# A change to a kernel

A Trainium2 kernel in raw Bass. Each change is traced through the code before it is run; then its result is given, and at the end why.

## The inputs

From the reference program:

~~~python
kernel_name = 'mk_macaron_d1_jaxref_r4_6ff480'
_drawn_inputs = setup_inputs
def setup_inputs(seed: int=0):
    np.random.seed(seed)
    _w = jnp.asarray
    def _L0_attn_setup():
        import jax, jax.numpy as jnp
        import numpy as np
        B, L, D_INNER, D_STATE, DT_RANK = (4, 256, 512, 16, 128)
        key = jax.random.key(seed)
        ks = jax.random.split(key, 4)
        x = jax.random.normal(ks[0], (B, L, D_INNER), dtype=jnp.float32)
        W_x = jax.random.normal(ks[1], (DT_RANK + 2 * D_STATE, D_INNER), dtype=jnp.float32) * 0.02
        W_dt = jax.random.uniform(ks[2], (D_INNER, DT_RANK), dtype=jnp.float32, minval=-0.1, maxval=0.1)
        b_dt = jax.random.normal(ks[3], (D_INNER,), dtype=jnp.float32) * 0.02
        A_log = jnp.log(jnp.tile(jnp.arange(1, D_STATE + 1, dtype=jnp.float32)[None, :], (D_INNER, 1)))
        D_param = jnp.ones((D_INNER,), dtype=jnp.float32)
        return {'x': x, 'W_x': W_x, 'W_dt': W_dt, 'b_dt': b_dt, 'A_log': A_log, 'D_param': D_param}
    _L0_attn_in = _L0_attn_setup()
    def _L0_ffn_setup():
        import jax, jax.numpy as jnp
        import numpy as np
        EPS = 1e-08
        def _quantize(w):
            gamma = jnp.mean(jnp.abs(w))
            return jnp.clip(jnp.round(w / (gamma + EPS)), -1.0, 1.0)
        def _bitlinear(x, w):
            return jnp.matmul(x, _quantize(w).T)
        key = jax.random.key(seed)
        k1, k2, k3, k4 = jax.random.split(key, 4)
        d, h = (512, 1408)
        x = jax.random.normal(k1, (4, 512, d), dtype=jnp.float32)
        w1 = jax.random.normal(k2, (h, d), dtype=jnp.float32)
        w2 = jax.random.normal(k3, (h, d), dtype=jnp.float32)
        w3 = jax.random.normal(k4, (d, h), dtype=jnp.float32)
        return {'x': x, 'w1': w1, 'w2': w2, 'w3': w3}
    _L0_ffn_in = _L0_ffn_setup()
    _d = {'L0_attn_x': _L0_attn_in['x'], 'L0_attn_W_x': _L0_attn_in['W_x'], 'L0_attn_W_dt': _L0_attn_in['W_dt'], 'L0_attn_b_dt': _L0_attn_in['b_dt'], 'L0_attn_A_log': _L0_attn_in['A_log'], 'L0_attn_D_param': _L0_attn_in['D_param'], 'L0_ffn_w1': _L0_ffn_in['w1'], 'L0_ffn_w2': _L0_ffn_in['w2'], 'L0_ffn_w3': _L0_ffn_in['w3']}
    _x0 = _d['L0_attn_x']
    _d['L0_attn_x'] = jax.random.normal(jax.random.fold_in(jax.random.key(seed), 1), (1, 2048, 512), dtype=_x0.dtype)
    del _x0
    return _d
def setup_inputs(seed=0):
    import zlib
    import numpy as np
    out = dict(_drawn_inputs(seed))
    spreads = {'L0_attn_D_param': (1.0, 0.6)}
    factors = {'L0_attn_W_x': 8.0, 'L0_attn_W_dt': 8.0, 'L0_attn_b_dt': 34.483, 'L0_attn_A_log': 8.0}
    for name, (base, spread) in spreads.items():
        noise = np.random.default_rng([zlib.crc32(name.encode()), seed]).standard_normal(out[name].shape)
        drawn = base * np.exp(spread * noise) if base else spread * noise
        out[name] = jnp.asarray(drawn.astype(out[name].dtype))
    for name, factor in factors.items():
        out[name] = (out[name] * factor).astype(out[name].dtype)
    return out
~~~

## The kernel

This version passes the check below. Parts that the changes do not touch are left out, as marked.

~~~python
from contextlib import ExitStack
import concourse.bass as bass
from concourse import mybir
F32 = mybir.dt.float32
F16 = mybir.dt.float16
BF16 = mybir.dt.bfloat16
ALU = mybir.AluOpType
ACT = mybir.ActivationFunctionType
P = 128
T, D, H = 2048, 512, 1408
NS, RANK = 16, 128
KD, KH = D // P, H // P
TC = 256
NC = T // TC
BC = 2 * NS
BC3 = 3 * BC
LN_EPS, Q_EPS = 1e-5, 1e-8
X_SCALE = 32.0
HID_SCALE = 2 * X_SCALE
def macaron(nc, xT, w_xT, w_dtT, b_dt, a_log, d_param, w1T, w2T, w3T, outT):
    ctx = ExitStack()
    with ctx:
        ctx.enter_context(nc.allow_non_contiguous_dma(reason="small per-channel parameters"))
        def sb(name, shape, dt=F32):
            return ctx.enter_context(nc.sbuf_tensor(name, shape, dt))
        def pb(name, shape):
            return ctx.enter_context(nc.psum_tensor(name, shape, F32))
        def sem(name):
            return ctx.enter_context(nc.semaphore(name))
# ... lines 30 to 34 left out
        h_all = shared[:, 0:NS * KD * TC].rearrange("p (n k t) -> p n k t", n=NS, k=KD)
# ... lines 36 to 41 left out
        mean_w = sb("mean_w", [P, P])
# ... lines 43 to 48 left out
        x_in = sb("x_in", [P, KD, TC])
        x1 = sb("x1", [P, KD, TC])
        x1d = sb("x1d", [P, 2, KD, TC])
        xln = sb("xln", [P, KD, TC])
        x2 = sb("x2", [P, KD, TC])
        centred = sb("centred", [P, KD, TC])
        square = sb("square", [P, KD, TC])
# ... lines 56 to 72 left out
        decay = [pb(f"decay{i}", [P, 2, TC]) for i in range(2)]
        bc_row = [pb(f"bc_row{i}", [P, 2, TC]) for i in range(2)]
        up = [pb(f"up{i}", [P, 2, TC]) for i in range(2)]
        stat = pb("stat", [P, 2, TC])
# ... lines 77 to 79 left out
        x_loaded = sem("x_loaded")
# ... lines 81 to 87 left out
        ln_square = [sem(f"ln{i}_square") for i in range(3)]
# ... lines 89 to 91 left out
        ln_out = [sem(f"ln{i}_out") for i in range(3)]
        ln_hi = [sem("ffn1_in_hi"), None, sem("ffn2_in_hi")]
        ln_lo = [sem("ffn1_in_lo"), None, sem("ffn2_in_lo")]
        up_done, tanh_done, hid_done = sem("up_done"), sem("tanh_done"), sem("hid_done")
        hi_done, lo_done = sem("hid_hi_done"), sem("hid_lo_done")
        down_done, down_read = sem("down_done"), sem("down_read")
        xz_done, dt_raw_done, bc_step = sem("xz_done"), sem("dt_raw_done"), sem("bc_step")
        z_done, z_read = sem("z_done"), sem("z_read")
        sp_exp, sp_w, sp_ln, sp_pool = sem("sp_exp"), sem("sp_w"), sem("sp_ln"), sem("sp_pool")
        u_done, x1d_done = sem("u_done"), sem("x1d_done")
        bc_done, decay_done = sem("bc_row_done"), sem("decay_done")
        dbx_done, scan_done = sem("dbx_done"), sem("scan_done")
        prod_done, y_done, x2_done = sem("prod_done"), sem("y_done"), sem("x2_done")
        def ffn1_pass(chunk):
            return chunk if isinstance(chunk, int) and chunk < 2 else 2 * (chunk - 1)
        def ffn2_pass(chunk):
            return chunk + NC if isinstance(chunk, int) and chunk >= NC - 2 else 2 * chunk + 3
        UP1 = {0: [0, 1, 2], 1: [3, 4], 2: [5, 6], 3: [7, 8], 4: [9, 10]}
        DOWN1 = {5: [0], 6: [1]}
        UP2 = {7: [0, 1], 8: [2, 3], 9: [4, 5], 10: [6, 7], 11: [8, 9], 12: [10]}
        DOWN2 = {13: [0], 14: [1]}
        def first(c):
            return isinstance(c, int) and c == 0
        def last(c):
            return isinstance(c, int) and c == NC - 1
        def before_last(c):
            return isinstance(c, int) and c == NC - 2
        def scan_all(engine, scan_chunk):
            scan_chunk(0, 0)
            with engine.Fori(0, (NC - 4) // 2) as i:
                for j in range(2):
                    scan_chunk(2 * i + 1 + j, (1 + j) % 2)
            for c in range(NC - 3, NC):
                scan_chunk(c, c % 2)
        def slot3(h):
            return h % 3
        def bcast(row):
            return row.unsqueeze(1).to_broadcast([P, KD, TC])
# ... lines 130 to 136 left out
            def load_x(c, tok):
                nc.sync.dma_start(x_in[:, :, :], x_v[:, :, tok]).then_inc(x_loaded, 16)
            def load_w(m):
                n_tiles = KD if m < 2 else KH
                width = H if m < 2 else D
                raw = w_raw[m].rearrange("p (k h) -> p k h", k=n_tiles)
                cuts = [n_tiles * q // KD for q in range(KD + 1)]
                for q in range(KD):
                    nc.sync.dma_start(raw[:, cuts[q]:cuts[q + 1], :],
                                      w_v[m][:, cuts[q]:cuts[q + 1], :]).then_inc(w_loaded[m][q], 16)
# ... lines 147 to 159 left out
            def scan_chunk(c, par):
                if not last(c) and not (isinstance(c, int) and c + 2 >= NC):
                    sp.wait_ge(down_read, 2 * ffn1_pass(c + 1) + 2)
                    load_x(c + 2, tokens(c + 2))
                if not first(c):
                    sp.wait_ge(down_read, 2 * ffn2_pass(c - 1) + 2)
                    store(c - 1)
            def tokens(c):
                return slice(c * TC, (c + 1) * TC) if isinstance(c, int) else bass.ds(c * TC, TC)
            def store(c):
                nc.sync.dma_start(out_v[:, :, tokens(c)], x2[:, :, :]).then_inc(x2_free, 16)
# ... lines 171 to 179 left out
        def _(pe):
            def mm(out, lhsT, rhs, start, stop):
                return nc.tensor.matmul(out, lhsT, rhs, start=start, stop=stop)
            def ln_mean_of(i, count, src):
                for k in range(KD):
                    ins = mm(stat[:, 0, :], mean_w[:, :], src[:, k, :], k == 0, k == KD - 1)
                ins.then_inc(ln_mean[i], 1)
            def ln_var_of(i, count):
                pe.wait_ge(ln_square[i], count)
                for k in range(KD):
                    ins = mm(stat[:, 1, :], mean_w[:, :], square[:, k, :], k == 0, k == KD - 1)
                ins.then_inc(ln_var[i], 1)
            def ffn_up(f, odd, which, h):
                unit = KH * f + h
                bank = up[(odd + h) % 2]
                if not (isinstance(f, int) and unit < 2):
                    pe.wait_ge(hid_done, unit - 1)
                for j, q in enumerate((q1, q2)):
                    n = 0
                    for k in range(KD):
                        for part in (x_hi, x_lo):
                            ins = mm(bank[:, j, :], q[:, k, h * P:(h + 1) * P], part[:, which, k, :], n == 0, n == 2 * KD - 1)
                            n += 1
                ins.then_inc(up_done, 1)
            def ffn_down(f, pair):
                if not (isinstance(f, int) and f == 0 and pair == 0):
                    pe.wait_ge(down_read, 2 * f + pair)
                pe.wait_ge(hi_done, KH * f + KH)
                pe.wait_ge(lo_done, KH * f + KH)
                for j in range(2):
                    m = 2 * pair + j
                    n = 0
                    for h in range(KH):
                        for part in (hid_hi, hid_lo):
                            ins = mm(down[:, j, :], q3[:, h, m * P:(m + 1) * P], part[:, h, :], n == 0, n == 2 * KH - 1)
                            n += 1
                ins.then_inc(down_done, 1)
            def project_xz(c):
                pe.wait_ge(ln_out[1], c + 1)
                for k in range(KD):
                    mm(stat[:, 0, :], wx[:, k, :], xln[:, k, :], k == 0, k == KD - 1)
                pe.wait_ge(ln_std[1], c + 1)
                for k in range(KD):
                    ins = mm(stat[0:BC3, 1, :], wbc[:, k, :], xln[:, k, :], k == 0, k == KD - 1)
                ins.then_inc(xz_done, 1)
            def project_dt(c, pair):
                pe.wait_ge(dt_raw_done, c + 1)
                pe.wait_ge(bc_step, 5 * c + 2)
                if pair == 1:
                    pe.wait_ge(z_read, KD * c + 2)
                for j in range(2):
                    m = 2 * pair + j
                    ins = mm(stat[:, j, :], wdt[:, m * P:(m + 1) * P], dt_raw[:, :], True, True)
                ins.then_inc(z_done, 1)
            def spread(bank, j, row, par):
                return mm(bc_row[bank][:, j, :], sel[:, row:row + 1].to_broadcast([BC3, P]), bc_parts[:, par, :], True, True)
            def rows(c, s, par):
                g = NS * c + s
                if s == NS - 1 and not last(c):
                    pe.wait_ge(bc_step, 5 * c + 10)
                if not (isinstance(g, int) and g < 1):
                    pe.wait_ge(dbx_done, g)
                if not (isinstance(g, int) and g < 3):
                    pe.wait_ge(prod_done, g - 2)
                if s < NS - 1:
                    ins = spread(s % 2, 0, s + 1, par)
                elif not last(c):
                    ins = spread(s % 2, 0, 0, 1 - par)
                if s > 0:
                    ins = spread(s % 2, 1, NS + s - 1, par)
                elif not first(c):
                    ins = spread(s % 2, 1, 2 * NS - 1, 1 - par)
                ins.then_inc(bc_done, 1)
# ... lines 253 to 282 left out
            rows(0, 0, 0)
            pe.wait_ge(x_loaded, 32)
            pe.wait_ge(z_read, KD)
            ln_mean_of(0, 2, x_in)
            ln_var_of(0, 2)
            def scan_chunk(c, par):
                odd1 = 1 if first(c) else 0
                odd2 = 0 if last(c) else 1
                for s in range(NS):
                    if s < NS - 1:
                        rows(c, s + 1, par)
                    elif not last(c):
                        rows(c + 1, 0, 1 - par)
                    if not last(c):
                        if s == 0:
                            pe.wait_ge(ln_hi[0], c + 2)
                            pe.wait_ge(ln_lo[0], c + 2)
                        for h in UP1.get(s, ()):
                            ffn_up(ffn1_pass(c + 1), odd1, 0, h)
                        for pair in DOWN1.get(s, ()):
                            ffn_down(ffn1_pass(c + 1), pair)
                        if s == 7:
                            pe.wait_ge(down_read, 2 * ffn1_pass(c + 1) + 2)
                            if first(c):
                                pe.wait_ge(ln_std[0], 2)
                            else:
                                pe.wait_ge(ln_std[2], c)
                            ln_mean_of(1, c + 2, x1)
                        if s == 8:
                            ln_var_of(1, c + 2)
                        if s == 10:
                            project_xz(c + 1)
                            project_dt(c + 1, 0)
                        if s == 11:
                            project_dt(c + 1, 1)
                        if not before_last(c):
                            if s == 12:
                                pe.wait_ge(x_loaded, 16 * (c + 3))
                                pe.wait_ge(z_read, KD * (c + 2))
                                ln_mean_of(0, c + 3, x_in)
                            if s == 13:
                                ln_var_of(0, c + 3)
                    if not first(c):
                        if s == 1:
                            pe.wait_ge(x2_done, c)
                            if not last(c):
                                pe.wait_ge(ln_std[0], c + 2)
                            else:
                                pe.wait_ge(z_read, KD * NC)
                            ln_mean_of(2, c, x2)
                        if s == 3:
                            ln_var_of(2, c)
                        if s == 7:
                            pe.wait_ge(ln_hi[2], c)
                            pe.wait_ge(ln_lo[2], c)
                        for h in UP2.get(s, ()):
                            ffn_up(ffn2_pass(c - 1), odd2, 1, h)
                        for pair in DOWN2.get(s, ()):
                            ffn_down(ffn2_pass(c - 1), pair)
            scan_all(pe, scan_chunk)
            pe.wait_ge(dbx_done, NS * NC)
            pe.wait_ge(prod_done, NS * NC - 2)
            spread(0, 1, 2 * NS - 1, (NC - 1) % 2).then_inc(bc_done, 1)
            pe.wait_ge(x2_done, NC)
            ln_mean_of(2, NC, x2)
            ln_var_of(2, NC)
# ... lines 349 to 355 left out
        def _(act):
            def ln_square_of(i, count):
                act.wait_ge(ln_centred[i], count)
                nc.scalar.activation(square[:, :, :], centred[:, :, :], ACT.Square).then_inc(ln_square[i], 1)
            def ln_std_of(i, count):
                act.wait_ge(ln_var[i], count)
                s = 1.0 if i == 1 else 1.0 / X_SCALE
                e = 0 if i == 1 else 1
                nc.scalar.activation(std[:, :], stat[:, 1, :], ACT.Sqrt, scale=s * s,
                                     bias=zero_eps[:, e:e + 1]).then_inc(ln_std[i], 1)
            def ln_hi_of(i, count, f):
                act.wait_ge(ln_out[i], count)
                if f is not None:
                    act.wait_ge(up_done, KH * f + KH)
                which = 0 if i == 0 else 1
                nc.scalar.activation(x_hi[:, which, :, :], centred[:, :, :], ACT.Copy).then_inc(ln_hi[i], 1)
            def gate(f, odd, h):
                unit = KH * f + h
                act.wait_ge(up_done, unit + 1)
                nc.scalar.activation(tanh[:, (odd + h) % 2, :], up[(odd + h) % 2][:, 0, :], ACT.Tanh,
                                     scale=0.5 / X_SCALE).then_inc(tanh_done, 1)
            def hidden_hi(f, odd, h):
                unit = KH * f + h
                act.wait_ge(hid_done, unit + 1)
                if h == 0 and not (isinstance(f, int) and f == 0):
                    act.wait_ge(down_done, 2 * f)
                nc.scalar.activation(hid_hi[:, h, :], hid[:, slot3(h), :], ACT.Copy).then_inc(hi_done, 1)
            def read_dt_raw(c):
                act.wait_ge(xz_done, c + 1)
                nc.scalar.activation(dt_raw[:, :], stat[:, 0, :], ACT.Copy).then_inc(dt_raw_done, 1)
            def read_z(c, m, par):
                act.wait_ge(z_done, 2 * c + m // 2 + 1)
                nc.scalar.activation(sp_e[:, m, :], stat[:, m % 2, :], ACT.Abs, bias=bdt[:, m:m + 1])
                nc.scalar.activation(dt[:, par, m, :], stat[:, m % 2, :], ACT.Relu,
                                     bias=bdt[:, m:m + 1]).then_inc(z_read, 1)
            def softplus_logs(c):
                act.wait_ge(z_read, KD * (c + 1))
                nc.scalar.activation(sp_e[:, :, :], sp_e[:, :, :], ACT.Exp, scale=-1.0).then_inc(sp_exp, 1)
                act.wait_ge(sp_exp, c + 1)
                act.wait_ge(x1d_done, KD * (c + 1))
                nc.scalar.activation(sp_l[:, :, :], sp_e[:, :, :], ACT.Ln, bias=one[:, 0:1]).then_inc(sp_ln, 1)
            def decays(c, n, par):
                g = NS * c + n
                if n == 0:
                    act.wait_ge(u_done, c + 1)
                for k in range(KD):
                    if k % 2 == 0 and not (isinstance(g, int) and g == 0):
                        act.wait_ge(scan_done, KD * (g - 1) + k + 2)
                    ins = nc.scalar.activation(decay[k // 2][:, k % 2, :], dt[:, par, k, :], ACT.Exp,
                                               scale=a_neg[:, k, n:n + 1])
                    if k % 2:
                        ins.then_inc(decay_done, 1)
            one = ones
            act.wait_ge(consts_ready, 3)
            ln_square_of(0, 1)
            ln_std_of(0, 1)
# ... lines 412 to 421 left out
            act.wait_ge(params_loaded, 16 * 8)
            nc.scalar.activation(a_neg[:, :, :], a_neg[:, :, :], ACT.Exp).then_inc(a_exp, 1)
            act.wait_ge(a_exp, 1)
            nc.scalar.activation(a_neg[:, :, :], a_neg[:, :, :], ACT.Copy, scale=-1.0).then_inc(a_ready, 1)
            act.wait_ge(a_ready, 1)
            for h in range(KH):
                gate(0, 0, h)
                if h:
                    hidden_hi(0, 0, h - 1)
            hidden_hi(0, 0, KH - 1)
            ln_square_of(1, 1)
            ln_std_of(1, 1)
            read_dt_raw(0)
            for m in range(KD):
                read_z(0, m, 0)
            softplus_logs(0)
            decays(0, 0, 0)
            act.wait_ge(sp_pool, 3)
            ln_square_of(0, 2)
            ln_std_of(0, 2)
            ln_hi_of(0, 2, 0)
            def scan_chunk(c, par):
                odd1 = 1 if first(c) else 0
                odd2 = 0 if last(c) else 1
                f1 = None if last(c) else ffn1_pass(c + 1)
                f2 = None if first(c) else ffn2_pass(c - 1)
                for s in range(NS):
                    if s < NS - 1:
                        decays(c, s + 1, par)
                    elif not last(c):
                        decays(c + 1, 0, 1 - par)
                    if not last(c):
                        for h in UP1.get(s, ()):
                            gate(f1, odd1, h)
                            if h:
                                hidden_hi(f1, odd1, h - 1)
                        if s == 4:
                            hidden_hi(f1, odd1, KH - 1)
                        if s == 8:
                            ln_square_of(1, c + 2)
                        if s == 9:
                            ln_std_of(1, c + 2)
                        if s == 10:
                            read_dt_raw(c + 1)
                            read_z(c + 1, 0, 1 - par)
                            read_z(c + 1, 1, 1 - par)
                        if s == 11:
                            read_z(c + 1, 2, 1 - par)
                            read_z(c + 1, 3, 1 - par)
                            softplus_logs(c + 1)
                        if not before_last(c):
                            if s == 13:
                                act.wait_ge(sp_pool, 3 * (c + 2))
                                ln_square_of(0, c + 3)
                            if s == 14:
                                ln_std_of(0, c + 3)
                            if s == 15:
                                ln_hi_of(0, c + 3, ffn1_pass(c + 1))
                    if not first(c):
                        if s == 2:
                            ln_square_of(2, c)
                        if s == 3:
                            ln_std_of(2, c)
                        if s == 5:
                            prev = None if isinstance(c, int) and c == 1 else ffn2_pass(c - 2)
                            ln_hi_of(2, c, prev)
                        for h in UP2.get(s, ()):
                            gate(f2, odd2, h)
                            if h:
                                hidden_hi(f2, odd2, h - 1)
                        if s == 12:
                            hidden_hi(f2, odd2, KH - 1)
            scan_all(act, scan_chunk)
            ln_square_of(2, NC)
            ln_std_of(2, NC)
            ln_hi_of(2, NC, ffn2_pass(NC - 2))
            for h in range(KH):
                gate(ffn2_pass(NC - 1), 1, h)
                if h:
                    hidden_hi(ffn2_pass(NC - 1), 1, h - 1)
            hidden_hi(ffn2_pass(NC - 1), 1, KH - 1)
        @block.vector
        def _(dve):
            def centre(i, count, src):
                dve.wait_ge(ln_mean[i], count)
                nc.vector.tensor_tensor(centred[:, :, :], src[:, :, :], bcast(stat[:, 0, :]),
                                        ALU.subtract).then_inc(ln_centred[i], 1)
            def normalise(i, count, out):
                dve.wait_ge(ln_std[i], count)
                nc.vector.reciprocal(rstd[:, :], std[:, :]).then_inc(ln_rstd[i], 1)
                dve.wait_ge(ln_rstd[i], count)
                nc.vector.tensor_tensor(out[:, :, :], centred[:, :, :], bcast(rstd[:, :]), ALU.mult).then_inc(ln_out[i], 1)
            def hidden(f, odd, h):
                unit = KH * f + h
                dve.wait_ge(tanh_done, unit + 1)
                if not (isinstance(f, int) and unit < 3):
                    dve.wait_ge(hi_done, unit - (1 if h < 2 else 2))
                    dve.wait_ge(lo_done, unit - (1 if h < 2 else 2))
                nc.vector.scalar_tensor_tensor(out=hid[:, slot3(h), :], in0=tanh[:, (odd + h) % 2, :], scalar=1.0,
                                               in1=up[(odd + h) % 2][:, 1, :], op0=ALU.add, op1=ALU.mult).then_inc(hid_done, 1)
            def residual(f, pair, dst, src):
                dve.wait_ge(down_done, 2 * f + pair + 1)
                two = slice(2 * pair, 2 * pair + 2)
                nc.vector.scalar_tensor_tensor(out=dst[:, two, :], in0=down[:, :, :], scalar=0.5 / HID_SCALE,
                                               in1=src[:, two, :], op0=ALU.mult, op1=ALU.add).then_inc(down_read, 1)
# ... lines 527 to 540 left out
            def add_d(c, par, m):
                if m == 0 and not (isinstance(c, int) and c < 2):
                    dve.wait_ge(x2_done, c - 1)
                ins = nc.vector.scalar_tensor_tensor(out=x1d[:, par, m, :], in0=xln[:, m, :], scalar=dpar[:, m:m + 1],
                                                     in1=x1[:, m, :], op0=ALU.mult, op1=ALU.add)
                ins.then_inc(x1d_done, 1)
            def softplus_w(c):
                dve.wait_ge(sp_exp, c + 1)
                nc.vector.tensor_scalar(sp_t[:, :, :], sp_e[:, :, :], 1.0, -1.0, ALU.add, ALU.add).then_inc(sp_w, 1)
            def times_b(c, n, par):
                g = NS * c + n
                if n == 0:
                    dve.wait_ge(u_done, c + 1)
                dve.wait_ge(bc_done, g + 1)
                if not (isinstance(g, int) and g < 2):
                    dve.wait_ge(scan_done, KD * (g - 1))
                nc.vector.tensor_tensor(dbx[:, n % 2, :, :], u[:, par, :, :], bcast(bc_row[(n + 1) % 2][:, 0, :]),
                                        ALU.mult).then_inc(dbx_done, 1)
            def scans(c, n):
                g = NS * c + n
                dve.wait_ge(dbx_done, g + 1)
                for k in range(KD):
                    if k % 2 == 0:
                        dve.wait_ge(decay_done, 2 * g + k // 2 + 1)
                    state = 0.0 if first(c) else h_all[:, n, k, TC - 1:TC]
                    nc.vector.tensor_tensor_scan(out=h_all[:, n, k, :], data0=decay[k // 2][:, k % 2, :],
                                                 data1=dbx[:, n % 2, k, :], initial=state,
                                                 op0=ALU.mult, op1=ALU.add).then_inc(scan_done, 1)
            def times_c(c, n, par):
                g = NS * c + n
                dve.wait_ge(scan_done, KD * (g + 1))
                dve.wait_ge(bc_done, g + 3)
                if n == 0:
                    out = y[:, par, :, :]
                    if not (isinstance(c, int) and c < 2):
                        dve.wait_ge(y_done, (NS - 1) * (c - 1) + 1)
                else:
                    out = prod[:, n % 2, :, :]
                    if not (isinstance(g, int) and g < 3):
                        dve.wait_ge(y_done, (NS - 1) * c + max(n - 2, 0))
                nc.vector.tensor_tensor(out, h_all[:, n, :, :], bcast(bc_row[(n + 1) % 2][:, 1, :]), ALU.mult).then_inc(prod_done, 1)
# ... lines 582 to 609 left out
            times_b(0, 0, 0)
            dve.wait_ge(sp_pool, 3)
            centre(0, 2, x_in)
            normalise(0, 2, centred)
            def scan_chunk(c, par):
                odd1 = 1 if first(c) else 0
                odd2 = 0 if last(c) else 1
                f1 = None if last(c) else ffn1_pass(c + 1)
                f2 = None if first(c) else ffn2_pass(c - 1)
                for s in range(NS):
                    scans(c, s)
                    if s < NS - 1:
                        times_b(c, s + 1, par)
                    elif not last(c):
                        times_b(c + 1, 0, 1 - par)
                    if s > 0:
                        times_c(c, s - 1, par)
                    elif not first(c):
                        times_c(c - 1, NS - 1, 1 - par)
                    if not last(c):
                        for h in UP1.get(s, ()):
                            hidden(f1, odd1, h)
                        for pair in DOWN1.get(s - 1, ()):
                            residual(f1, pair, x1, x_in)
                        if s == 8:
                            centre(1, c + 2, x1)
                        if s == 9:
                            normalise(1, c + 2, xln)
                        if s == 10:
                            split_bc(c + 1, 1 - par)
                        if s == 11:
                            for m in range(KD):
                                add_d(c + 1, 1 - par, m)
                            softplus_w(c + 1)
                        if not before_last(c):
                            if s == 12:
                                dve.wait_ge(sp_pool, 3 * (c + 2))
                                centre(0, c + 3, x_in)
                            if s == 14:
                                normalise(0, c + 3, centred)
                    if not first(c):
                        if s == 2:
                            centre(2, c, x2)
                        if s == 4:
                            normalise(2, c, centred)
                        for h in UP2.get(s, ()):
                            hidden(f2, odd2, h)
                        if s - 1 in DOWN2:
                            for pair in DOWN2[s - 1]:
                                residual(f2, pair, x2, x2)
# ... lines 660 to 668 left out
        def _(pool):
            def ln_lo_of(i, count, f):
                pool.wait_ge(ln_hi[i], count)
                which = 0 if i == 0 else 1
                nc.gpsimd.tensor_tensor(x_lo[:, which, :, :], centred[:, :, :], x_hi[:, which, :, :],
                                        ALU.subtract).then_inc(ln_lo[i], 1)
            def hidden_lo(f, h):
                unit = KH * f + h
                pool.wait_ge(hi_done, unit + 1)
                nc.gpsimd.tensor_tensor(hid_lo[:, h, :], hid[:, slot3(h), :], hid_hi[:, h, :], ALU.subtract).then_inc(lo_done, 1)
            def softplus(c, par):
                pool.wait_ge(sp_w, c + 1)
                nc.gpsimd.tensor_tensor(sp_t[:, :, :], sp_e[:, :, :], sp_t[:, :, :], ALU.subtract).then_inc(sp_pool, 1)
                pool.wait_ge(sp_pool, 3 * c + 1)
                pool.wait_ge(sp_ln, c + 1)
                nc.gpsimd.tensor_tensor(sp_t[:, :, :], sp_l[:, :, :], sp_t[:, :, :], ALU.add).then_inc(sp_pool, 1)
                pool.wait_ge(sp_pool, 3 * c + 2)
                nc.gpsimd.tensor_tensor(dt[:, par, :, :], dt[:, par, :, :], sp_t[:, :, :], ALU.add).then_inc(sp_pool, 1)
                pool.wait_ge(sp_pool, 3 * c + 3)
                nc.gpsimd.tensor_tensor(u[:, par, :, :], dt[:, par, :, :], xln[:, :, :], ALU.mult).then_inc(u_done, 1)
            def add_y(c, n, par):
                g = NS * c + n
                pool.wait_ge(prod_done, g + 1)
                if n > 1:
                    pool.wait_ge(y_done, (NS - 1) * c + n - 1)
                nc.gpsimd.tensor_tensor(y[:, par, :, :], y[:, par, :, :], prod[:, n % 2, :, :], ALU.add).then_inc(y_done, 1)
            def make_x2(c, par):
                pool.wait_ge(y_done, (NS - 1) * (c + 1))
                pool.wait_ge(x1d_done, KD * (c + 1))
                pool.wait_ge(x2_free, 16 * (c + 1))
                nc.gpsimd.tensor_tensor(x2[:, :, :], x1d[:, par, :, :], y[:, par, :, :], ALU.add).then_inc(x2_done, 1)
            nc.gpsimd.memset(x2[:, 0, 0:1], 0.0).then_inc(x2_free, 16)
            nc.gpsimd.memset(sel[:, :], 0.0).then_inc(sel_zeroed, 1)
            pool.wait_ge(sel_zeroed, 1)
            for r in range(3):
                nc.gpsimd.affine_select(out=sel[:, :], in_=sel[:, :], compare_op=ALU.not_equal, fill=1.0,
                                        base=-r * BC, pattern=[[-1, BC]], channel_multiplier=1).then_inc(sel_step, 1)
                pool.wait_ge(sel_step, r + 1)
            ln_lo_of(0, 1, None)
            for h in range(KH):
                hidden_lo(0, h)
            softplus(0, 0)
            ln_lo_of(0, 2, 0)
            def scan_chunk(c, par):
                f1 = None if last(c) else ffn1_pass(c + 1)
                f2 = None if first(c) else ffn2_pass(c - 1)
                for s in range(NS):
                    if s == 1 and not first(c):
                        make_x2(c - 1, 1 - par)
                    if s == 0 and not first(c):
                        add_y(c - 1, NS - 1, 1 - par)
                    if s >= 2:
                        add_y(c, s - 1, par)
                    if not last(c):
                        for h in UP1.get(s, ()):
                            hidden_lo(f1, h)
                        if s == 12:
                            softplus(c + 1, 1 - par)
                        if s == 15 and not before_last(c):
                            ln_lo_of(0, c + 3, None)
                    if not first(c):
                        if s == 5:
                            ln_lo_of(2, c, None)
                        for h in UP2.get(s, ()):
                            hidden_lo(f2, h)
            scan_all(pool, scan_chunk)
            add_y(NC - 1, NS - 1, (NC - 1) % 2)
            make_x2(NC - 1, (NC - 1) % 2)
# ... lines 737 to 739 left out
def kernel(L0_attn_x, L0_attn_W_x, L0_attn_W_dt, L0_attn_b_dt, L0_attn_A_log, L0_attn_D_param,
# ... lines 741 to 744 left out
    def laid(a):
        return np.ascontiguousarray(a)
# ... lines 747 to 758 left out
    args = [nc.dram_tensor(name, a.shape, mybir.dt.from_np(a.dtype), kind="ExternalInput").ap()
            for name, a in arrays.items()]
    out = nc.dram_tensor("outT", (D, T), F32, kind="ExternalOutput").ap()
# ... lines 762 to 765 left out
~~~

## The check

Each version is built for the chip and then run in the instruction-level simulator with its race detector on. The run must end, and the outputs must be finite and agree with the reference within bounds. A version can fail by a data race, a semaphore race, a deadlock, NaN or inf, wrong values, a read of memory that it has not written, or a refusal by the build. The simulator fills memory that was never written with NaN and refuses most reads of bytes that still belong to an earlier tile.

## Change 1, to the kernel above

~~~diff
--- before.py
+++ after.py
@@ -92,6 +92,8 @@
         ln_out = [sem(f"ln{i}_out") for i in range(3)]
         ln_hi = [sem("ffn1_in_hi"), None, sem("ffn2_in_hi")]
         ln_lo = [sem("ffn1_in_lo"), None, sem("ffn2_in_lo")]
+        fold_x = [sem(f"ln{i}_fold_x") for i in range(3)]
+        fold_sq = [sem(f"ln{i}_fold_sq") for i in range(3)]
         up_done, tanh_done, hid_done = sem("up_done"), sem("tanh_done"), sem("hid_done")
         hi_done, lo_done = sem("hid_hi_done"), sem("hid_lo_done")
         down_done, down_read = sem("down_done"), sem("down_read")
@@ -106,10 +108,17 @@
             return chunk if isinstance(chunk, int) and chunk < 2 else 2 * (chunk - 1)
         def ffn2_pass(chunk):
             return chunk + NC if isinstance(chunk, int) and chunk >= NC - 2 else 2 * chunk + 3
-        UP1 = {0: [0, 1, 2], 1: [3, 4], 2: [5, 6], 3: [7, 8], 4: [9, 10]}
-        DOWN1 = {5: [0], 6: [1]}
-        UP2 = {7: [0, 1], 8: [2, 3], 9: [4, 5], 10: [6, 7], 11: [8, 9], 12: [10]}
+        UP1 = {0: [0, 1], 1: [2, 3], 2: [4, 5], 3: [6, 7], 4: [8, 9], 5: [10]}
+        DOWN1 = {6: [0], 7: [1]}
+        UP2 = {5: [0], 6: [1], 8: [2, 3], 9: [4, 5], 10: [6, 7], 11: [8, 9], 12: [10]}
         DOWN2 = {13: [0], 14: [1]}
+        def units(s, c):
+            found = []
+            if not last(c):
+                found += [(ffn1_pass(c + 1), 1 if first(c) else 0, 0, h) for h in UP1.get(s, ())]
+            if not first(c):
+                found += [(ffn2_pass(c - 1), 0 if last(c) else 1, 1, h) for h in UP2.get(s, ())]
+            return found
         def first(c):
             return isinstance(c, int) and c == 0
         def last(c):
@@ -181,13 +190,20 @@
             def mm(out, lhsT, rhs, start, stop):
                 return nc.tensor.matmul(out, lhsT, rhs, start=start, stop=stop)
             def ln_mean_of(i, count, src):
-                for k in range(KD):
-                    ins = mm(stat[:, 0, :], mean_w[:, :], src[:, k, :], k == 0, k == KD - 1)
+                if src is None:
+                    pe.wait_ge(fold_x[i], 2 * count)
+                n = KD if src is not None else 1
+                for k in range(n):
+                    ins = mm(stat[:, 0, :], mean_w[:, :], (centred if src is None else src)[:, k, :], k == 0, k == n - 1)
                 ins.then_inc(ln_mean[i], 1)
-            def ln_var_of(i, count):
-                pe.wait_ge(ln_square[i], count)
-                for k in range(KD):
-                    ins = mm(stat[:, 1, :], mean_w[:, :], square[:, k, :], k == 0, k == KD - 1)
+            def ln_var_of(i, count, folded=False):
+                if folded:
+                    pe.wait_ge(fold_sq[i], 2 * count)
+                else:
+                    pe.wait_ge(ln_square[i], count)
+                n = 1 if folded else KD
+                for k in range(n):
+                    ins = mm(stat[:, 1, :], mean_w[:, :], square[:, k, :], k == 0, k == n - 1)
                 ins.then_inc(ln_var[i], 1)
             def ffn_up(f, odd, which, h):
                 unit = KH * f + h
@@ -286,30 +302,28 @@
             ln_mean_of(0, 2, x_in)
             ln_var_of(0, 2)
             def scan_chunk(c, par):
-                odd1 = 1 if first(c) else 0
-                odd2 = 0 if last(c) else 1
                 for s in range(NS):
                     if s < NS - 1:
                         rows(c, s + 1, par)
                     elif not last(c):
                         rows(c + 1, 0, 1 - par)
+                    for f, odd, which, h in units(s, c):
+                        if h == 0:
+                            pe.wait_ge(ln_hi[2 * which], c if which else c + 2)
+                            pe.wait_ge(ln_lo[2 * which], c if which else c + 2)
+                        if which == 0 or s not in DOWN1:
+                            ffn_up(f, odd, which, h)
                     if not last(c):
-                        if s == 0:
-                            pe.wait_ge(ln_hi[0], c + 2)
-                            pe.wait_ge(ln_lo[0], c + 2)
-                        for h in UP1.get(s, ()):
-                            ffn_up(ffn1_pass(c + 1), odd1, 0, h)
                         for pair in DOWN1.get(s, ()):
                             ffn_down(ffn1_pass(c + 1), pair)
-                        if s == 7:
-                            pe.wait_ge(down_read, 2 * ffn1_pass(c + 1) + 2)
+                        if s == 8:
                             if first(c):
                                 pe.wait_ge(ln_std[0], 2)
                             else:
                                 pe.wait_ge(ln_std[2], c)
-                            ln_mean_of(1, c + 2, x1)
-                        if s == 8:
-                            ln_var_of(1, c + 2)
+                            ln_mean_of(1, c + 2, None)
+                        if s == 9:
+                            ln_var_of(1, c + 2, True)
                         if s == 10:
                             project_xz(c + 1)
                             project_dt(c + 1, 0)
@@ -317,26 +331,22 @@
                             project_dt(c + 1, 1)
                         if not before_last(c):
                             if s == 12:
-                                pe.wait_ge(x_loaded, 16 * (c + 3))
                                 pe.wait_ge(z_read, KD * (c + 2))
-                                ln_mean_of(0, c + 3, x_in)
-                            if s == 13:
-                                ln_var_of(0, c + 3)
+                                ln_mean_of(0, c + 3, None)
+                            if s == 14:
+                                ln_var_of(0, c + 3, True)
+                    for f, odd, which, h in units(s, c):
+                        if which == 1 and s in DOWN1:
+                            ffn_up(f, odd, which, h)
                     if not first(c):
                         if s == 1:
-                            pe.wait_ge(x2_done, c)
                             if not last(c):
                                 pe.wait_ge(ln_std[0], c + 2)
                             else:
                                 pe.wait_ge(z_read, KD * NC)
-                            ln_mean_of(2, c, x2)
+                            ln_mean_of(2, c, None)
                         if s == 3:
-                            ln_var_of(2, c)
-                        if s == 7:
-                            pe.wait_ge(ln_hi[2], c)
-                            pe.wait_ge(ln_lo[2], c)
-                        for h in UP2.get(s, ()):
-                            ffn_up(ffn2_pass(c - 1), odd2, 1, h)
+                            ln_var_of(2, c, True)
                         for pair in DOWN2.get(s, ()):
                             ffn_down(ffn2_pass(c - 1), pair)
             scan_all(pe, scan_chunk)
@@ -374,7 +384,7 @@
                 act.wait_ge(up_done, unit + 1)
                 nc.scalar.activation(tanh[:, (odd + h) % 2, :], up[(odd + h) % 2][:, 0, :], ACT.Tanh,
                                      scale=0.5 / X_SCALE).then_inc(tanh_done, 1)
-            def hidden_hi(f, odd, h):
+            def hidden_hi(f, h):
                 unit = KH * f + h
                 act.wait_ge(hid_done, unit + 1)
                 if h == 0 and not (isinstance(f, int) and f == 0):
@@ -394,17 +404,17 @@
                 act.wait_ge(sp_exp, c + 1)
                 act.wait_ge(x1d_done, KD * (c + 1))
                 nc.scalar.activation(sp_l[:, :, :], sp_e[:, :, :], ACT.Ln, bias=one[:, 0:1]).then_inc(sp_ln, 1)
-            def decays(c, n, par):
+            def decays(c, n, par, pair):
                 g = NS * c + n
-                if n == 0:
-                    act.wait_ge(u_done, c + 1)
-                for k in range(KD):
-                    if k % 2 == 0 and not (isinstance(g, int) and g == 0):
-                        act.wait_ge(scan_done, KD * (g - 1) + k + 2)
-                    ins = nc.scalar.activation(decay[k // 2][:, k % 2, :], dt[:, par, k, :], ACT.Exp,
+                if n == 0 and pair == 0:
+                    act.wait_ge(sp_pool, 3 * (c + 1))
+                if not (isinstance(g, int) and g == 0):
+                    act.wait_ge(scan_done, KD * (g - 1) + 2 * pair + 2)
+                for j in range(2):
+                    k = 2 * pair + j
+                    ins = nc.scalar.activation(decay[pair][:, j, :], dt[:, par, k, :], ACT.Exp,
                                                scale=a_neg[:, k, n:n + 1])
-                    if k % 2:
-                        ins.then_inc(decay_done, 1)
+                ins.then_inc(decay_done, 1)
             one = ones
             act.wait_ge(consts_ready, 3)
             ln_square_of(0, 1)
@@ -427,36 +437,37 @@
             for h in range(KH):
                 gate(0, 0, h)
                 if h:
-                    hidden_hi(0, 0, h - 1)
-            hidden_hi(0, 0, KH - 1)
+                    hidden_hi(0, h - 1)
+            hidden_hi(0, KH - 1)
             ln_square_of(1, 1)
             ln_std_of(1, 1)
             read_dt_raw(0)
             for m in range(KD):
                 read_z(0, m, 0)
             softplus_logs(0)
-            decays(0, 0, 0)
+            decays(0, 0, 0, 0)
+            decays(0, 0, 0, 1)
             act.wait_ge(sp_pool, 3)
             ln_square_of(0, 2)
             ln_std_of(0, 2)
             ln_hi_of(0, 2, 0)
             def scan_chunk(c, par):
-                odd1 = 1 if first(c) else 0
-                odd2 = 0 if last(c) else 1
-                f1 = None if last(c) else ffn1_pass(c + 1)
-                f2 = None if first(c) else ffn2_pass(c - 1)
                 for s in range(NS):
-                    if s < NS - 1:
-                        decays(c, s + 1, par)
-                    elif not last(c):
-                        decays(c + 1, 0, 1 - par)
+                    gates = units(s, c)
+                    for pair in range(2):
+                        if s < NS - 1:
+                            decays(c, s + 1, par, pair)
+                        elif not last(c):
+                            decays(c + 1, 0, 1 - par, pair)
+                        for f, odd, which, h in gates[pair:pair + 1]:
+                            gate(f, odd, h)
+                    for f, odd, which, h in units(s - 1, c):
+                        if not (which == 1 and h < 2 and s < 8):
+                            hidden_hi(f, h)
+                    if s == 8 and not first(c):
+                        hidden_hi(ffn2_pass(c - 1), 0)
+                        hidden_hi(ffn2_pass(c - 1), 1)
                     if not last(c):
-                        for h in UP1.get(s, ()):
-                            gate(f1, odd1, h)
-                            if h:
-                                hidden_hi(f1, odd1, h - 1)
-                        if s == 4:
-                            hidden_hi(f1, odd1, KH - 1)
                         if s == 8:
                             ln_square_of(1, c + 2)
                         if s == 9:
@@ -485,12 +496,6 @@
                         if s == 5:
                             prev = None if isinstance(c, int) and c == 1 else ffn2_pass(c - 2)
                             ln_hi_of(2, c, prev)
-                        for h in UP2.get(s, ()):
-                            gate(f2, odd2, h)
-                            if h:
-                                hidden_hi(f2, odd2, h - 1)
-                        if s == 12:
-                            hidden_hi(f2, odd2, KH - 1)
             scan_all(act, scan_chunk)
             ln_square_of(2, NC)
             ln_std_of(2, NC)
@@ -498,8 +503,8 @@
             for h in range(KH):
                 gate(ffn2_pass(NC - 1), 1, h)
                 if h:
-                    hidden_hi(ffn2_pass(NC - 1), 1, h - 1)
-            hidden_hi(ffn2_pass(NC - 1), 1, KH - 1)
+                    hidden_hi(ffn2_pass(NC - 1), h - 1)
+            hidden_hi(ffn2_pass(NC - 1), KH - 1)
         @block.vector
         def _(dve):
             def centre(i, count, src):
@@ -556,14 +561,14 @@
                     dve.wait_ge(scan_done, KD * (g - 1))
                 nc.vector.tensor_tensor(dbx[:, n % 2, :, :], u[:, par, :, :], bcast(bc_row[(n + 1) % 2][:, 0, :]),
                                         ALU.mult).then_inc(dbx_done, 1)
-            def scans(c, n):
+            def scans(c, n, pair):
                 g = NS * c + n
                 dve.wait_ge(dbx_done, g + 1)
-                for k in range(KD):
-                    if k % 2 == 0:
-                        dve.wait_ge(decay_done, 2 * g + k // 2 + 1)
+                dve.wait_ge(decay_done, 2 * g + pair + 1)
+                for j in range(2):
+                    k = 2 * pair + j
                     state = 0.0 if first(c) else h_all[:, n, k, TC - 1:TC]
-                    nc.vector.tensor_tensor_scan(out=h_all[:, n, k, :], data0=decay[k // 2][:, k % 2, :],
+                    nc.vector.tensor_tensor_scan(out=h_all[:, n, k, :], data0=decay[pair][:, j, :],
                                                  data1=dbx[:, n % 2, k, :], initial=state,
                                                  op0=ALU.mult, op1=ALU.add).then_inc(scan_done, 1)
             def times_c(c, n, par):
@@ -612,12 +617,14 @@
             centre(0, 2, x_in)
             normalise(0, 2, centred)
             def scan_chunk(c, par):
-                odd1 = 1 if first(c) else 0
-                odd2 = 0 if last(c) else 1
                 f1 = None if last(c) else ffn1_pass(c + 1)
                 f2 = None if first(c) else ffn2_pass(c - 1)
                 for s in range(NS):
-                    scans(c, s)
+                    finish = units(s - 1, c)
+                    for pair in range(2):
+                        for f, odd, which, h in finish[pair:pair + 1]:
+                            hidden(f, odd, h)
+                        scans(c, s, pair)
                     if s < NS - 1:
                         times_b(c, s + 1, par)
                     elif not last(c):
@@ -627,8 +634,6 @@
                     elif not first(c):
                         times_c(c - 1, NS - 1, 1 - par)
                     if not last(c):
-                        for h in UP1.get(s, ()):
-                            hidden(f1, odd1, h)
                         for pair in DOWN1.get(s - 1, ()):
                             residual(f1, pair, x1, x_in)
                         if s == 8:
@@ -652,8 +657,6 @@
                             centre(2, c, x2)
                         if s == 4:
                             normalise(2, c, centred)
-                        for h in UP2.get(s, ()):
-                            hidden(f2, odd2, h)
                         if s - 1 in DOWN2:
                             for pair in DOWN2[s - 1]:
                                 residual(f2, pair, x2, x2)
@@ -686,6 +689,13 @@
                 nc.gpsimd.tensor_tensor(dt[:, par, :, :], dt[:, par, :, :], sp_t[:, :, :], ALU.add).then_inc(sp_pool, 1)
                 pool.wait_ge(sp_pool, 3 * c + 3)
                 nc.gpsimd.tensor_tensor(u[:, par, :, :], dt[:, par, :, :], xln[:, :, :], ALU.mult).then_inc(u_done, 1)
+            def fold(sems, count, dst, src):
+                nc.gpsimd.tensor_tensor(dst[:, 0:2, :], src[:, 0:2, :], src[:, 2:4, :], ALU.add).then_inc(sems, 1)
+                pool.wait_ge(sems, 2 * count - 1)
+                nc.gpsimd.tensor_tensor(dst[:, 0, :], dst[:, 0, :], dst[:, 1, :], ALU.add).then_inc(sems, 1)
+            def fold_squares(i, count):
+                pool.wait_ge(ln_square[i], count)
+                fold(fold_sq[i], count, square, square)
             def add_y(c, n, par):
                 g = NS * c + n
                 pool.wait_ge(prod_done, g + 1)
@@ -705,32 +715,54 @@
                                         base=-r * BC, pattern=[[-1, BC]], channel_multiplier=1).then_inc(sel_step, 1)
                 pool.wait_ge(sel_step, r + 1)
             ln_lo_of(0, 1, None)
+            pool.sem_inc(fold_x[0], 4)
+            pool.sem_inc(fold_sq[0], 4)
+            pool.sem_inc(fold_x[1], 2)
+            pool.sem_inc(fold_sq[1], 2)
             for h in range(KH):
                 hidden_lo(0, h)
             softplus(0, 0)
             ln_lo_of(0, 2, 0)
             def scan_chunk(c, par):
-                f1 = None if last(c) else ffn1_pass(c + 1)
-                f2 = None if first(c) else ffn2_pass(c - 1)
                 for s in range(NS):
                     if s == 1 and not first(c):
                         make_x2(c - 1, 1 - par)
+                        pool.wait_ge(x2_done, c)
+                        pool.wait_ge(ln_hi[0], NC if last(c) else c + 2)
+                        fold(fold_x[2], c, centred, x2)
                     if s == 0 and not first(c):
                         add_y(c - 1, NS - 1, 1 - par)
                     if s >= 2:
                         add_y(c, s - 1, par)
+                    for f, odd, which, h in units(s - 1, c):
+                        if not (which == 1 and h < 2 and s < 8):
+                            hidden_lo(f, h)
+                    if s == 8 and not first(c):
+                        hidden_lo(ffn2_pass(c - 1), 0)
+                        hidden_lo(ffn2_pass(c - 1), 1)
+                    if not first(c):
+                        if s == 3:
+                            fold_squares(2, c)
+                        if s == 5:
+                            ln_lo_of(2, c, None)
                     if not last(c):
-                        for h in UP1.get(s, ()):
-                            hidden_lo(f1, h)
+                        if s == 8:
+                            pool.wait_ge(down_read, 2 * ffn1_pass(c + 1) + 2)
+                            if not first(c):
+                                pool.wait_ge(ln_hi[2], c)
+                            fold(fold_x[1], c + 2, centred, x1)
+                        if s == 9:
+                            fold_squares(1, c + 2)
                         if s == 12:
                             softplus(c + 1, 1 - par)
-                        if s == 15 and not before_last(c):
+                            if not before_last(c):
+                                pool.wait_ge(x_loaded, 16 * (c + 3))
+                                fold(fold_x[0], c + 3, centred, x_in)
+                    if not last(c) and not before_last(c):
+                        if s == 14:
+                            fold_squares(0, c + 3)
+                        if s == 15:
                             ln_lo_of(0, c + 3, None)
-                    if not first(c):
-                        if s == 5:
-                            ln_lo_of(2, c, None)
-                        for h in UP2.get(s, ()):
-                            hidden_lo(f2, h)
             scan_all(pool, scan_chunk)
             add_y(NC - 1, NS - 1, (NC - 1) % 2)
             make_x2(NC - 1, (NC - 1) % 2)
~~~

### Trace

1. Hunks in order.
- Semaphores `fold_x[3]` and `fold_sq[3]` are added.
- `UP1`, `DOWN1` and `UP2` are rescheduled. `units(s, c)` merges both passes' units, so s=5 holds ffn1 h=10 and ffn2 h=0.
- PE: the mean reads `centred[:, 0]` and the variance reads `square[:, 0]` after folds. ffn_up follows `units`, the ln_hi/ln_lo waits move to the h == 0 unit, and the `x_loaded` and `x2_done` waits go.
- ACT: decays are split by pair, gates are placed between pairs, and `hidden_hi` moves one step later. n=0 waits on `sp_pool` instead of `u_done`.
- DVE: scans are split by pair, and `hidden` moves one step later.
- Pool: `fold` and `fold_squares` are added, with four `sem_inc` credits. `hidden_lo` moves one step later.

2. Unit order. For middle c, f1 = 2c and f2 = 2(c-1)+3 = 2c+1. Unit 11f1+10 is followed by 11f2, so the sequence is contiguous. Banks: h=10 with odd 0 gives bank 0, and h=0 with odd 1 gives bank 1. At c=0, f1=1 and odd=1, so unit 11 uses bank 1. At c=7, f2=14 and odd=0, so unit 154 uses bank 0. `pe.wait_ge(hid_done, unit - 1)` still covers the reader two units back.

3. Fold counts. `fold_x[0]` starts at 4. The first in-loop fold has count 3, raises it to 5, waits for 5 and raises it to 6; PE waits for 2*3 = 6. `fold_x[1]` starts at 2 and has count 2: 3, then 4. `fold_x[2]` starts at 0 and has count 1: 1, then 2. `fold_sq` follows the same numbers. All increments come from Pool, so no foreign increment can meet these waits. The operands are SBUF fp32, which GpSimd may read and write.

4. Does the fold overwrite a live `centred`?
- At s=1 Pool waits `ln_hi[0]`, and its wait for `x2_done`, which its own `make_x2` raises after its own ln_lo, covers that ln_lo's read.
- At s=8 it waits `ln_hi[2]`.
- At s=12 softplus has waited `sp_w`. That follows sp_exp, z_read, the projection and `ln_out[1]`, so normalise(1) has finished.
- `square` is next written by ACT after `ln_std_of`, whose `ln_var` wait follows PE's read of the fold.
These close.

5. Removed waits. DVE `centre(0, c+3, x_in)` reads x_in after `ln_mean[0]`, which follows `fold_x[0]`, which follows Pool's `x_loaded` wait. `x2_done` is likewise waited on by Pool before its fold. `sp_pool >= 3(c+1)` means dt is final; decays do not read u, and `times_b` keeps its `u_done` wait.

6. Chunk c=0, run by hand.
- f1=1, and unit 11 needs hid_done 10, which is already met. At s=1, unit 13 needs hid_done 12, supplied by DVE `hidden` h=0 at the head of its s=1, before scans.
- ACT s=1 decays need scan_done 6, from scans(0,1,pair 0), which follow that hidden. The gate for h=0 was issued at ACT s=0, so nothing is circular.
- h=10 is gated at s=5, hidden at s=6 and converted to hi at ACT s=6; ffn_down at PE s=6 gets hi_done 22.
- At s=8 DVE's centre needs Pool's fold, which is behind add_y(0,7). Its times_c(0,7) comes earlier in DVE s=8, as does the second residual; the first is in s=7.
- At s=14, ln_var, ln_std and normalise need Pool's fold behind add_y(0,13), fed by an earlier DVE instruction of s=14.
Chunk 0 completes on these lines.

7. The hid ring across passes. Deferred hi/lo of ffn2 h=0,1 run at s=8. `hidden` h=0 at DVE s=6 needs hi_done unit-1, meaning h=9 of f1, converted at s=5. h=1 needs h=10, converted at s=6. h=3 at s=9 needs hi of h=0, placed at s=8. hid_hi slot 0 is protected by `down_done >= 2*f`. As far as this ring goes, the deferral is consistent.

8. Where is ffn2's input ready relative to its first unit? Take c=1, the first Fori trip, where `first(c)` is false. DVE `centre(2,...)` is at s=2, ACT square at s=2, Pool `fold_squares` at s=3, ACT std at s=3 and DVE normalise at s=4. None of these stops. ACT's `ln_hi_of(2, c, prev)` remains at s == 5.

PE at s=5: `units(5, 1)` is [(2, 0, 0, 10), (3, 1, 1, 0)]. For the second entry h == 0, so PE executes `pe.wait_ge(ln_hi[2], 1)` before `ffn_up(3, 1, 1, 0)`, unit 33.

ACT at s=5: `gates = units(s, c)` holds the same two. Pair 0 issues `gate(2, 0, 10)`. Pair 1 issues `gate(3, 1, 0)`, whose first line is `act.wait_ge(up_done, unit + 1)`, that is 34. Only afterwards does ACT's program reach the s == 5 block containing `ln_hi_of(2, 1, ...)`.

9. Can either wait be met otherwise? up_done reaches 34 only when PE finishes unit 33. ln_hi[2] is incremented only by `ln_hi_of` with i=2, and the first printed call is this one. In the old code the first ffn2 gate was at s=7, after it. ACT's wait holds its in-order stream, so ln_hi cannot overtake it. Pool's `ln_lo_of(2, 1)` also waits on `ln_hi[2]`. PE waits for ACT and ACT waits for PE, with no schedule dependence. The left-out ACT lines precede params setup; nothing printed credits `ln_hi[2]`, and the matching counts c in PE and Pool leave no room for a credit.

10. Remaining places. For c=7, gates[0] at s=5 is ffn2 h=0, with the same inversion. `units(s-1)` at s=0 is empty on all engines, and s=15 has no unit, so none is lost at a chunk boundary. The decay banks keep their scan_done and decay_done pairing: 2g+pair+1 against KD*(g-1)+2*pair+2.

11. Weighing. The folds, credits and deferred hidden steps close, and no race was found in chunk 0 or early chunk 1. The certain fault is the cycle at chunk 1, step 5: ACT's gate for ffn2 h=0 precedes the ACT copy that PE needs to produce that unit. The forecast is a deadlock there.

Verdict before the run: it deadlocks (chance of passing: 3 in 100).

### Result

The version deadlocked.

~~~text
DeadlockException: Deadlock detected!
simulate(): machine quiescent with 9 timeline(s) still parked — deadlock:
  Core 0: ACT waits for PE, PE waits for ACT.
  The program has branches, so an instruction said to be still to come may never run.
  Core 0: ACT is stuck at I-4861 (Activation, kernel.py:385): up_done (Sem156) is 33 and must be >= 34. PE I-899 (Matmult, kernel.py:191) adds 1 on each pass of its loop, and PE is stuck in that loop at I-1124; 109 more instructions would add to it.
  Core 0: PE is stuck at I-1124 (EventSemaphore, just before kernel.py:191): ffn2_in_hi (Sem147) is 0 and must be >= 1. ACT I-4878 (Activation, kernel.py:381) would add 1, but comes 4 instructions after I-4861, where ACT is stuck; 5 more instructions would add to it.
  Core 0: SP is stuck at I-10127 (FusedRegOps, just before kernel.py:147): down_read (Sem162) is 4 and must be >= 6. DVE I-6954 (TensorScalarPtr, kernel.py:530) would add 1, but comes 28 instructions after I-6893, where DVE is stuck; 19 more instructions would add to it.
  Core 0: PL is stuck at I-9290 (TensorTensor, kernel.py:681): hid_hi_done (Sem159) is 30 and must be >= 31. ACT I-4749 (Activation, kernel.py:392) adds 1 on each pass of its loop, and ACT is stuck in that loop at I-4861; 109 more instru
~~~

## Trying a fix

Steps 8 and 9 found it: ACT I-4861 is `gate` wanting `up_done` 34; PE I-1124 wants `ffn2_in_hi` 1. The late `hidden_hi` loop closes cycles too: through Pool's `ln_lo_of` at s=5 and `ffn_down` at s=6. Both must precede `gate`.

~~~diff
--- before.py
+++ after.py
@@ -460,9 +460,13 @@
                         elif not last(c):
                             decays(c + 1, 0, 1 - par, pair)
+                        if pair == 0:
+                            for f, odd, which, h in units(s - 1, c):
+                                if not (which == 1 and h < 2 and s < 8):
+                                    hidden_hi(f, h)
+                            if s == 5 and not first(c):
+                                prev = None if isinstance(c, int) and c == 1 else ffn2_pass(c - 2)
+                                ln_hi_of(2, c, prev)
                         for f, odd, which, h in gates[pair:pair + 1]:
                             gate(f, odd, h)
-                    for f, odd, which, h in units(s - 1, c):
-                        if not (which == 1 and h < 2 and s < 8):
-                            hidden_hi(f, h)
                     if s == 8 and not first(c):
                         hidden_hi(ffn2_pass(c - 1), 0)
@@ -494,7 +498,4 @@
                         if s == 3:
                             ln_std_of(2, c)
-                        if s == 5:
-                            prev = None if isinstance(c, int) and c == 1 else ffn2_pass(c - 2)
-                            ln_hi_of(2, c, prev)
             scan_all(act, scan_chunk)
             ln_square_of(2, NC)
~~~

ACT now waits only for DVE's earlier `hidden` and `normalise` before either gate. Pool can pass `hidden_lo` and supply `ln_lo[2]`, and PE gets hi of h=10 before the s=6 `ffn_up`. Every count keeps its order, including chunk 7, whose h=0 gate is in pair 0. The moved conversions wait for `hidden` behind pair 0's scans, fed one step earlier. The remaining risk is a race among the folds or left-out lines. Chance of passing: 85 in 100.

The patched version passed the check.

The run confirms that the patched version ends with accepted outputs in the simulator; it was not run on a chip. It cures the deadlock, but no run tested the two moves apart. "Both must precede" is too strong: Pool's or PE's order could break the later cycles. "Waits only for" omits `scan_done` and `up_done`. `hidden_hi` now precedes the gates at steps other than 5 and 6 too, where these cycles do not arise, so the patch orders more than they need.

## Why change 1 failed

The rule comes from the code: each engine runs its instructions in program order, so a wait may not stand ahead of the instruction that lets its partner supply the count.

Before the change, the first ffn2 `gate` stood at s=7, after `ln_hi_of(2, c, prev)` at s=5, and `ffn_down` at s=6 had no ffn2 unit around it.

The same rule decides the two cycles behind the first (neither run alone). At s=5 Pool issues `hidden_lo` before `ln_lo_of(2, c, None)`. It needs ACT's conversions of h=8 and h=9, which stood behind the ffn2 `gate`, while PE waits for `ln_lo[2]`.

At s=6 PE ran `ffn_down` before the deferred `ffn_up` of ffn2 h=1. `ffn_down` needs the `hi_done` of h=10, which ACT issued only after the `gate` of that same ffn2 unit.

A chip would hang too: the Trainium skill's page on debugging hangs names an unsatisfiable set of semaphore waits as a cause.

The trace in hindsight. Steps 8 and 9 decided it, and their numbers hold.

Step 7 counts the slots and waits of the `hid` ring rightly, but for middle chunks its "converted at s=5" for h=9 and "converted at s=6" for h=10 are false, because those instructions are never reached. The first stands behind `gate(3, 1, 0)`. At s=6, `hidden_hi` of h=10 stands behind `gate(3, 1, 1)`, which needs `up_done` 35. PE issues that unit only after `ffn_down`, which needs `hi_done` 33. This is a further deadlock (not run alone), and the patched version lacks it.

Step 11 repeats the error in "deferred hidden steps close".

The result settles that no left-out line had credited `ln_hi[2]`: `ffn2_in_hi` is 0.

To carry over. When work is moved to another step of a hand-scheduled multi-engine loop, list each engine's instructions within that step in program order and check that no wait stands ahead of an instruction that its partner needs, directly or through a third engine, before that wait can be met. Repeat this for every step the moved units touch, since a first cycle can hide others.
